# LSTM neighbour aggregation, then edge-conditioned message passing, with layer normalisation

A Trainium2 kernel in raw Bass, and a series of changes to it. Each change is traced through the code, then its result is given.

The kernel first projects 6250 node rows to LSTM gate inputs in DRAM (`gates`). The gpsimd engine then gathers them by index into five slots of `rows`, for 17 steps of 13 node chunks, while the tensor engine transposes them into PSUM and the scalar and vector engines run the cell. A linear layer, a residual and a normalisation follow, and the projected nodes go to DRAM as `table`. Inside `nc.Fori(0, rounds)` gpsimd gathers 832 sender tiles into a four-deep ring, an MLP on the edge attributes weights them, and one-hot matmuls sum them per receiver window into `acc`. Engines are ordered by counting semaphores; those of the loop are listed in `e_sems` and cleared by gpsimd between rounds.

## The inputs

The reference program's inputs, by name, type and shape:

~~~text
x: float32 [6250, 128]
src: int32 [106250]
dst: int32 [106250]
edge_attr_4: float32 [106250, 4]
edge_attr_8: float32 [106250, 8]
L0_gnn_w_ih: float32 [512, 128]
L0_gnn_w_hh: float32 [512, 128]
L0_gnn_b_ih: float32 [512]
L0_gnn_b_hh: float32 [512]
L0_gnn_w_lin: float32 [128, 128]
L0_gnn_b_lin: float32 [128]
L1_gnn_W_up_s: float32 [32, 32]
L1_gnn_W_up_v: float32 [32, 32]
L1_gnn_A1: float32 [8, 64]
L1_gnn_b1: float32 [64]
L1_gnn_A2: float32 [64, 64]
L1_gnn_b2: float32 [64]
L1_gnn_A3: float32 [64, 128]
L1_gnn_W_out_s: float32 [64, 32]
L1_gnn_W_out_v: float32 [64, 32]
~~~

## The kernel

This version passes the check below. Parts that the changes do not touch are left out, as marked.

~~~python
from contextlib import ExitStack
import numpy as np
import concourse.bass as bass
from concourse import mybir
F32 = mybir.dt.float32
F32R = mybir.dt.float32r
I32 = mybir.dt.int32
BF16 = mybir.dt.bfloat16
ALU = mybir.AluOpType
ACT = mybir.ActivationFunctionType
P = 128
NODES, DIM, HID = 6250, 128, 128
EDGES = 106250
STEPS = EDGES // NODES
MUL = 32
NODE_TILES = -(-NODES // P)
NODE_COLS = NODE_TILES * P
LAST_ROWS = NODES - (NODE_TILES - 1) * P
CHUNK = 512
CHUNKS = [(c, min(CHUNK, NODE_COLS - c)) for c in range(0, NODE_COLS, CHUNK)]
NCH = len(CHUNKS)
FOURS = [range(n, min(n + 4, NODE_TILES)) for n in range(0, NODE_TILES, 4)]
WORK = [(t, c) for t in range(STEPS) for c in range(NCH)]
GATES = (0, 2, 1, 3)
SLOTS = 5
GROUP = 8
HALF = GROUP // 2
SUPER = 64
EDGE_TILES = -(-(-(-EDGES // P)) // SUPER) * SUPER
NGROUP = EDGE_TILES // GROUP
NHALF = 2 * NGROUP
QUAD = 64
ROUNDS = NODE_TILES
TURN = NODE_COLS
FAR = 1 << 24
MSG = 2 * P
RING = 4
def window_starts():
    centre = (np.arange(EDGE_TILES) + 0.5) * P * NODES / EDGES
    return np.clip(np.rint((centre - P / 2) / QUAD), 0, (TURN - P) // QUAD).astype(int)
START = window_starts()
WINDOWS = [np.flatnonzero(START == g) for g in np.unique(START)]
NWIN = len(WINDOWS)
FIRST = {int(w[0]): i for i, w in enumerate(WINDOWS)}
LAST = {int(w[-1]): i for i, w in enumerate(WINDOWS)}
WINDOW_OF = {int(tile): i for i, w in enumerate(WINDOWS) for tile in w}
def build(nc, t):
    ctx = ExitStack()
    with ctx:
        def sb(name, shape, dt=F32, scope=ctx):
            return scope.enter_context(nc.sbuf_tensor(name, shape, dt))
        def ps(name, shape, dt=F32, scope=ctx):
            return scope.enter_context(nc.psum_tensor(name, shape, dt))
        def sem(name):
            return ctx.enter_context(nc.semaphore(name))
        x1 = sb("x1", [P, NODE_TILES, DIM])
        dst = sb("dst", [P, EDGE_TILES])
        rel = sb("rel", [P, EDGE_TILES])
        base_row = sb("base_row", [P, EDGE_TILES])
        base_turn = sb("base_turn", [P, EDGE_TILES])
        iota = sb("iota", [P, P])
        src_index = sb("src_index", [P, EDGE_TILES], I32)
        attr = sb("attr", [P, 4, EDGE_TILES])
        ones = sb("ones", [P, P])
        ident = sb("ident", [P, P])
        eps = sb("eps", [P, 1])
        w_up = sb("w_up", [P, P])
        a1 = sb("a1", [P, GROUP * P])
        a2 = sb("a2", [P, P])
        a3 = sb("a3", [P, P])
        b12 = sb("b12", [P, 2])
        w_out = sb("w_out", [P, MSG])
        w_lin = sb("w_lin", [P, P])
        b_lin = sb("b_lin", [P, 1])
        rounds_word = sb("rounds_word", [1, 1], I32)
        stats = sb("stats", [P, NODE_TILES, 6])
        moments = sb("moments", [P, NODE_TILES, 2])
        rstd = sb("rstd", [P, NODE_TILES])
        slot_cols = 4 * 4 * HID
        pool_cols = SLOTS * slot_cols + 2 * CHUNK
        shared = sb("shared", [P, NODE_COLS + pool_cols])
        acc = shared[:, 0:NODE_TILES * MSG].rearrange("p (n f) -> p n f", f=MSG)
        banks = [ps(f"bank{i}", [P, 512]) for i in range(8)]
        s_const = sem("s_const")
        s_wait = [sem(f"s_gather{i}") for i in range(SLOTS)]
        def flat_view(tile):
            return tile[:].rearrange("p a n -> p (a n)")
        def flat(tile, slot):
            return tile[:, slot].rearrange("p a n -> p (a n)")
        def root(act_e, c, s_mom, s_sqrt):
            tiles = slice(FOURS[c][0], FOURS[c][-1] + 1)
            act_e.wait_ge(s_mom, c + 1)
            act_e.activation(rstd[:, tiles], moments[:, tiles, 1], ACT.Sqrt, bias=eps[:]).then_inc(s_sqrt, 1)
        def normalise(dve, residual, s_sum, s_st, s_mom, s_sqrt, s_rstd, s_norm):
            def moments_of(c):
                dve.wait_ge(s_st, c + 1)
                for n in FOURS[c]:
                    last = dve.bn_aggr(moments[:, n, :], stats[:, n, :])
                last.then_inc(s_mom, 1)
            def invert(c):
                tiles = slice(FOURS[c][0], FOURS[c][-1] + 1)
                dve.wait_ge(s_sqrt, c + 1)
                dve.reciprocal(rstd[:, tiles], rstd[:, tiles]).then_inc(s_rstd, 1)
            def stats_of(c):
                dve.wait_ge(s_sum, c + 1)
                for n in FOURS[c]:
                    last = dve.bn_stats(stats[:, n, :], x1[:, n, :])
                last.then_inc(s_st, 1)
            def scale_rows(c):
                dve.wait_ge(s_rstd, c + 1)
                for n in FOURS[c]:
                    last = dve.tensor_scalar(x1[:, n, :], x1[:, n, :], moments[:, n, 0:1], rstd[:, n:n + 1],
                                             ALU.subtract, ALU.mult)
                last.then_inc(s_norm, 1)
            n = len(FOURS)
            for c in range(n + 2):
                if c < n:
                    residual(c)
                if 1 <= c <= n:
                    moments_of(c - 1)
                if c >= 2:
                    invert(c - 2)
                if c < n:
                    stats_of(c)
                if c >= 2:
                    scale_rows(c - 2)
        with ExitStack() as scope:
            cell = shared[:, 0:NODE_COLS]
            pool_of = shared[:, NODE_COLS:NODE_COLS + pool_cols]
            rows = pool_of[:, 0:SLOTS * slot_cols].rearrange("p (s j n) -> p s j n", s=SLOTS, j=4)
            candidate = pool_of[:, SLOTS * slot_cols:pool_cols].rearrange("p (s n) -> p s n", s=2)
            x_t = cell
            in_rows = pool_of[:, 0:8 * CHUNK].rearrange("p (s n) -> p s n", s=8)
# ... lines 134 to 137 left out
            not_below = flat_view(lin_t)[:, 0:EDGE_TILES]
            count = sb("count", [P, 1], scope=scope)
            missed = sb("missed", [1, 1], scope=scope)
            bias2 = sb("bias2", [P, 8], scope=scope)
# ... lines 142 to 150 left out
            inside = up[:].rearrange("p s j d -> p (s j d)")[:, 0:EDGE_TILES]
            s_wts, s_idx, s_rest = sem("s_wts"), sem("s_idx"), sem("s_rest")
            s_xt = [sem(f"s_xt{i}") for i in range(5)]
            s_in, s_sumb, s_set, s_hi_x, s_lo_x = (sem(n) for n in ("s_in", "s_sumb", "s_set", "s_hi_x", "s_lo_x"))
            s_row = [sem("s_row_vector"), sem("s_row_scalar")]
            s_store = [sem(f"s_store{i}") for i in range(8)]
            s_turned, s_gate, s_act = sem("s_turned"), sem("s_gate"), sem("s_act")
            s_cell, s_tanh, s_hidden = sem("s_cell"), sem("s_tanh"), sem("s_hidden")
            s_ig, s_fc, s_prep, s_count = sem("s_ig"), sem("s_fc"), sem("s_prep"), sem("s_count")
            s_split, s_new, s_hi, s_slot = sem("s_split"), sem("s_new"), sem("s_hi"), sem("s_slot")
            first = 4
            parts = [np.arange(first), *np.array_split(np.arange(first, NODE_TILES), 4)]
            def part_cols(i):
                return slice(int(parts[i][0]) * P, int(parts[i][-1] + 1) * P)
# ... lines 165 to 169 left out
            with nc.Block() as block:
                @block.sync
                def _(sp):
                    sp.dma_start(w_ih, t["w_ih"]).then_inc(s_wts, 16)
                    for i in range(len(parts)):
                        sp.dma_start(x_t[:, part_cols(i)], t["x_t"][:, part_cols(i)]).then_inc(s_xt[i], 16)
                    sp.dma_start(dst_int, t["dst"]).then_inc(s_const, 16)
                    sp.dma_start(base_row[:], t["base_row"]).then_inc(s_const, 16)
                    sp.dma_start(base_turn[:], t["base_turn"]).then_inc(s_const, 16)
                    for tile, name in ((w_hh, "w_hh"), (w_lin[:], "w_lin"), (ident[:], "ident"),
                                       (seq_index[:], "seq_index"), (bias2[:], "bias2")):
                        sp.dma_start(tile, t[name]).then_inc(s_idx, 16)
                    for n in range(NODE_TILES):
                        sp.wait_ge(s_row[n % 2], n // 2 + 1)
                        sp.dma_start(t["gates"][n * P:(n + 1) * P, :], in_rows[:, n % 8, :]).then_inc(s_store[n % 8], 16)
                    for i in range(8):
                        sp.wait_ge(s_store[i], 16 * len(range(i, NODE_TILES, 8)))
                @block.gpsimd
                def _(pool):
                    pool.memset(ones[:], 1.0)
                    pool.memset(eps[:], 1e-5).then_inc(s_set, 1)
                    pool.wait_ge(s_set, 1)
                @block.tensor
                def _(pe):
                    for i, part in enumerate(parts):
                        pe.wait_ge(s_lo_x, i + 2)
                        for n in map(int, part):
                            if n >= 8:
                                pe.wait_ge(s_row[n % 2], n // 2 - 3)
                            nodes = slice(n * P, (n + 1) * P)
                            for x, w in ((h_lo, w_hi), (h_hi, w_lo), (h_hi, w_hi)):
                                last = pe.matmul(banks[n % 8][:], x[:, nodes], w[:], start=(x is h_lo),
                                                 stop=(x is h_hi and w is w_hi))
                            last.then_inc(s_in, 1)
                    pe.wait_ge(s_set, 1)
                    pe.wait_ge(s_row[1], NODE_TILES // 2)
                    pe.wait_ge(s_prep, 5)
                    pe.matmul(banks[7][0:1, 0:1], count[:], ones[:, 0:1], start=True, stop=True).then_inc(s_count, 1)
                @block.scalar
                def _(act_e):
                    def high(i):
                        act_e.wait_ge(s_xt[i], 16)
                        act_e.activation(h_hi[:, part_cols(i)], x_t[:, part_cols(i)], ACT.Copy).then_inc(s_hi_x, 1)
                    high(0)
                    high(1)
                    for i, part in enumerate(parts):
                        for n in map(int, part):
                            if n % 2:
                                copy_row(act_e, n, lambda out, bank: act_e.activation(out, bank, ACT.Copy))
                            if n == part[0] and i + 2 < len(parts):
                                high(i + 2)
                @block.vector
                def _(dve):
# ... lines 223 to 232 left out
                    def as_number():
                        dve.wait_ge(s_const, 48)
                        dve.tensor_copy(dst[:], dst_int).then_inc(s_prep, 1)
# ... lines 236 to 245 left out
                    def per_partition():
                        dve.wait_ge(s_prep, 4)
                        dve.tensor_reduce(count[:], inside, mybir.AxisListType.X, ALU.add).then_inc(s_prep, 1)
                    def high_weights():
                        dve.wait_ge(s_idx, 16 * 5)
                        dve.tensor_tensor(bias2[:, 0:4], bias2[:, 0:4], bias2[:, 4:8], ALU.add)
                        dve.tensor_copy(lin_hi[:], w_lin[:]).then_inc(s_split, 1)
                    def low_weights():
                        dve.wait_ge(s_split, 2)
                        dve.tensor_tensor(lin_lo[:], w_lin[:], lin_hi[:].bitcast(F32), ALU.subtract)
                    besides = [as_number, relative, not_before, not_after, per_partition, high_weights, low_weights]
                    for i, part in enumerate(parts):
                        for n in map(int, part):
                            if n % 2 == 0:
                                copy_row(dve, n, dve.tensor_copy)
                                if n >= NODE_TILES // 4 and besides:
                                    besides.pop(0)()
                            if n == part[0] + 1 and i + 2 < len(parts):
                                low(i + 2)
                    for step in besides:
                        step()
                    dve.wait_ge(s_count, 1)
                    dve.tensor_scalar(missed[:], banks[7][0:1, 0:1], float(EDGES), float(ROUNDS - 1),
                                      ALU.is_lt, ALU.mult).then_inc(s_prep, 1)
                    dve.wait_ge(s_prep, 6)
                    dve.tensor_scalar(rounds_word[:], missed[:], 1.0, None, ALU.add).then_inc(s_prep, 1)
                    dve.wait_ge(s_prep, 7)
            with nc.Block() as block:
                @block.sync
                def _(sp):
                    small = [(tile[:], t[name]) for tile, name in (
                        (src_index, "src"), (w_up, "w_up"), (a1, "a1"), (a2, "a2"),
                        (a3, "a3"), (b12, "b12"), (w_out, "w_out"), (b_lin, "b_lin"), (iota, "iota"))]
                    large = [(x1[:, tiles[0]:tiles[-1] + 1, :].rearrange("p a d -> p (a d)"),
                              t["x_nodes"][:, tiles[0] * DIM:(tiles[-1] + 1) * DIM]) for tiles in FOURS]
                    large += [(attr[:, k, :], t["attr4"][:, k * EDGE_TILES:(k + 1) * EDGE_TILES]) for k in range(4)]
                    loads = small + large
                    for i, (tile, source) in enumerate(loads):
                        sp.wait_ge(s_act, 8 * (i + 1))
                        sp.dma_start(tile, source).then_inc(s_rest, 16)
                    sp.wait_ge(s_rest, 16 * len(loads))
                @block.gpsimd
                def _(pool):
                    pool.wait_ge(s_idx, 64)
                    for k, (step, c) in enumerate(WORK):
                        if SLOTS <= k < NCH + SLOTS:
                            pool.wait_ge(s_gate, 4 * (k - SLOTS + 1))
                        elif k >= SLOTS:
                            pool.wait_ge(s_turned, k - SLOTS + 1 - NCH)
                        c0, width = CHUNKS[c]
                        for j in range(width // P):
                            col = (c0 // P + j) * STEPS + step
                            pool.indirect_dma_start(
                                out=rows[:, k % SLOTS, j, :], out_offset=None, in_=t["gates"],
                                in_offset=bass.IndirectOffsetOnAxis(ap=seq_index[:, col:col + 1], axis=0),
                            ).then_inc(s_wait[k % SLOTS], 16)
                @block.tensor
                def _(pe):
                    def turn_gate(k, q):
                        step, c = WORK[k]
                        bank, cols = banks[4 * (k % 2) + q], slice(GATES[q] * HID, (GATES[q] + 1) * HID)
                        if k >= 2 and q == 0:
                            if k - 2 < NCH:
                                pe.wait_ge(s_cell, k - 1)
                            else:
                                pe.wait_ge(s_ig, k - 1 - NCH)
                        if k >= 2 and q == 2:
                            if k - 2 < NCH:
                                pe.wait_ge(s_act, 4 * (k - 2) + 3)
                            else:
                                pe.wait_ge(s_cell, k - 1)
                        if k >= 2 and q == 3:
                            pe.wait_ge(s_hidden, k - 1)
                        for j in range(CHUNKS[c][1] // P):
                            last = pe.matmul(bank[:, j * P:(j + 1) * P], rows[:, k % SLOTS, j, cols], ident[:],
                                             is_transpose=True, start=(j == 0), stop=False,
                                             skip_group_check=True)
                        if step == 0:
                            last.then_inc(s_gate, 1)
                        elif q == 3:
                            last.then_inc(s_turned, 1)
                    def from_hidden(k, q):
                        c0, width = CHUNKS[WORK[k][1]]
                        bank, cols = banks[4 * (k % 2) + q], slice(GATES[q] * HID, (GATES[q] + 1) * HID)
                        for w, h in ((w_lo, h_hi), (w_hi, h_lo), (w_hi, h_hi)):
                            last = pe.matmul(bank[:, 0:width], w[:, cols], h[:, c0:c0 + width],
                                             start=False, stop=(w is w_hi and h is h_hi),
                                             skip_group_check=True)
                        last.then_inc(s_gate, 1)
                    landed = [0] * SLOTS
                    pe.wait_ge(s_idx, 64)
                    for k, (step, c) in enumerate(WORK):
                        c0, width = CHUNKS[c]
                        landed[k % SLOTS] += 16 * (width // P)
                        pe.wait_ge(s_wait[k % SLOTS], landed[k % SLOTS])
                        turn_gate(k, 0)
                        turn_gate(k, 1)
# ... lines 343 to 352 left out
                def _(act_e):
                    def tanh_cell(k):
                        c0, width = CHUNKS[WORK[k][1]]
                        act_e.wait_ge(s_cell, k + 1)
                        if k >= 2:
                            act_e.wait_ge(s_new, k - 1)
                        act_e.activation(tanh_c[:, k % 2, 0:width], cell[:, c0:c0 + width],
                                         ACT.Tanh).then_inc(s_tanh, 1)
                    for k, (step, c) in enumerate(WORK):
                        width = CHUNKS[c][1]
                        for q, gate in enumerate(GATES):
                            n = 4 * k + q
                            if q == 2 and k:
                                tanh_cell(k - 1)
                            values = banks[n % 8][:, 0:width]
                            act_e.wait_ge(s_gate, n + 1)
                            act_e.activation(candidate[:, k % 2, 0:width] if gate == 2 else values, values,
                                             ACT.Tanh if gate == 2 else ACT.Sigmoid,
                                             bias=bias2[:, gate:gate + 1]).then_inc(s_act, 1)
                    tanh_cell(len(WORK) - 1)
# ... lines 373 to 423 left out
            x1t = tanh_c[:].rearrange("p a (b d) -> p a b d", d=P)
            s_po, s_sum, s_st, s_mom, s_sqrt, s_rstd, s_norm = (sem(n) for n in (
                "s_po", "s_sum", "s_st", "s_mom", "s_sqrt", "s_rstd", "s_norm"))
            s_lin, s_back = sem("s_lin"), sem("s_back")
            s_x1t, s_x1c, s_upp, s_up = (sem(n) for n in ("s_x1t", "s_x1c", "s_upp", "s_up"))
            s_table = [sem(f"s_table{i}") for i in range(2)]
            s_zero = sem("s_zero")
            with nc.Block() as block:
                @block.gpsimd
                def _(pool):
                    pool.memset(shared[:, 0:NODE_TILES * MSG], 0.0).then_inc(s_zero, 1)
                    pool.wait_ge(s_zero, 1)
                @block.tensor
                def _(pe):
# ... lines 438 to 445 left out
                    def turn_back(c):
# ... lines 447 to 452 left out
                        last.then_inc(s_back, 1)
                    def turn(c):
                        pe.wait_ge(s_norm, c + 1)
                        if c >= 2:
# ... lines 457 to 468 left out
                    for c in range(len(FOURS) + 5):
# ... lines 470 to 473 left out
                        if 4 <= c < len(FOURS) + 4:
                            turn(c - 4)
                        if 5 <= c:
                            project(c - 5)
                @block.vector
                def _(dve):
                    def residual(c):
                        tiles = FOURS[c]
                        here = x1[:, tiles[0]:tiles[-1] + 1, :]
                        dve.wait_ge(s_back, c + 1)
                        dve.tensor_tensor(here, here, banks[6 + c % 2][:, 0:P * len(tiles)].rearrange(
                            "p (a d) -> p a d", d=P), ALU.add).then_inc(s_sum, 1)
                    normalise(dve, residual, s_sum, s_st, s_mom, s_sqrt, s_rstd, s_norm)
                @block.scalar
                def _(act_e):
                    def copy_linear(c):
                        width = P * len(FOURS[c])
                        act_e.wait_ge(s_po, c + 1)
                        if c >= 2:
                            act_e.wait_ge(s_back, c - 1)
                        act_e.activation(lin_t[:, c % 2, 0:width], banks[c % 2][:, 0:width], ACT.Identity,
                                         bias=b_lin[:]).then_inc(s_lin, 1)
                    def copy_turned(c):
                        width = P * len(FOURS[c])
                        act_e.wait_ge(s_x1t, c + 1)
                        if c >= 2:
                            act_e.wait_ge(s_upp, c - 1)
                        act_e.activation(flat(x1t, c % 2)[:, 0:width], banks[2 + c % 2][:, 0:width],
                                         ACT.Copy).then_inc(s_x1c, 1)
                    def copy_projected(c):
                        width = P * len(FOURS[c])
                        act_e.wait_ge(s_upp, c + 1)
                        if c >= 2:
                            act_e.wait_ge(s_table[c % 2], 16 * (c // 2))
                        act_e.activation(flat(up, c % 2)[:, 0:width], banks[4 + c % 2][:, 0:width], ACT.Copy,
                                         scale=float(1 / np.sqrt(np.float32(MUL)))).then_inc(s_up, 1)
                    for c in range(len(FOURS) + 5):
                        if c < len(FOURS):
                            copy_linear(c)
                        if 2 <= c < len(FOURS) + 2:
                            root(act_e, c - 2, s_mom, s_sqrt)
                        if 4 <= c < len(FOURS) + 4:
                            copy_turned(c - 4)
                        if 5 <= c:
                            copy_projected(c - 5)
                @block.sync
                def _(sp):
                    for c, tiles in enumerate(FOURS):
                        sp.wait_ge(s_up, c + 1)
                        sp.dma_start(t["table"][tiles[0] * P:(tiles[-1] + 1) * P, :].rearrange("(a p) d -> p a d", p=P),
                                     up[:, c % 2, 0:len(tiles), :]).then_inc(s_table[c % 2], 16)
                    for i in range(2):
                        sp.wait_ge(s_table[i], 16 * len(range(i, len(FOURS), 2)))
        feats = sb("feats", [P, 2, 512])
        h1 = sb("h1", [P, 2, 512])
        h2 = sb("h2", [P, 2, 512])
        sender = sb("sender", [P, 4, HALF, P])
        msg = sb("msg", [P, RING, HALF, 8, MUL])
        side = sb("side", [P, 2, HALF, 3, MUL])
        select = sb("select", [P, RING, HALF, P])
        wrap = sb("wrap", [P, EDGE_TILES])
        e_rel, e_turn = sem("e_rel"), sem("e_turn")
        e_feats = [sem("e_feats0"), sem("e_feats1")]
        e_gather = [sem(f"e_gather{i}") for i in range(4)]
        e_p1, e_h1, e_p2, e_h2, e_w, e_scaled = (sem(n) for n in ("e_p1", "e_h1", "e_p2", "e_h2", "e_w", "e_scaled"))
        e_sel, e_msg, e_half, e_acc = (sem(n) for n in ("e_sel", "e_msg", "e_half", "e_acc"))
        e_side, e_free, e_next = (sem(n) for n in ("e_side", "e_free", "e_next"))
        e_sems = [e_rel, e_turn, *e_feats, *e_gather, e_p1, e_h1, e_p2, e_h2, e_w, e_scaled,
                  e_sel, e_msg, e_half, e_acc, e_side, e_free, e_next]
        mlp_bank, weight_bank, scaled_bank, acc_bank = banks[0], banks[1:3], banks[3:5], banks[5:7]
        slot_bank = banks[7][:, 0:P].rearrange("p (j n) -> p j n", j=1)
        rounds = nc.values_load(rounds_word[0:1, 0:1], min_val=1, max_val=ROUNDS)
        with nc.Fori(0, rounds):
            with nc.Block() as block:
                @block.sync
                def _(sp):
                    for s in range(EDGE_TILES // SUPER):
                        if s >= 2:
                            sp.wait_ge(e_p1, GROUP * (s - 1))
                        sp.dma_start(feats[:, s % 2, :], t["attr8"][s]).then_inc(e_feats[s % 2], 16)
                @block.gpsimd
                def _(pool):
                    for hg in range(NHALF):
                        if hg >= 4:
                            pool.wait_ge(e_msg, hg - 3)
                        for j in range(HALF):
                            tile = hg * HALF + j
                            pool.indirect_dma_start(
                                out=sender[:, hg % 4, j, :], out_offset=None, in_=t["table"],
                                in_offset=bass.IndirectOffsetOnAxis(ap=src_index[:, tile:tile + 1], axis=0),
                            ).then_inc(e_gather[hg % 4], 16)
                @block.tensor
                def _(pe):
                    def mlp1(g):
                        if g >= NGROUP:
                            return
                        s, b = divmod(g, SUPER // GROUP)
                        if b == 0:
                            pe.wait_ge(e_feats[s % 2], 16 * (s // 2 + 1))
                        if g:
                            pe.wait_ge(e_h2, g)
                        pe.matmul(mlp_bank[:], a1[:, b * P:(b + 1) * P], feats[:, s % 2, :],
                                  start=True, stop=True).then_inc(e_p1, 1)
                    def mlp2(g):
                        if g >= NGROUP:
                            return
                        pe.wait_ge(e_h1, g + 1)
                        pe.matmul(mlp_bank[:], a2[:], h1[:, g % 2, :], start=True, stop=True).then_inc(e_p2, 1)
                    def mlp3(hg):
                        if hg >= NHALF:
                            return
                        g, half = divmod(hg, 2)
                        if half == 0:
                            pe.wait_ge(e_h2, g + 1)
                        if hg >= 2:
                            pe.wait_ge(e_scaled, 2 * (hg - 1))
                        for j in range(HALF):
                            channels = slice(64 * half, 64 * half + 64)
                            last = pe.matmul(weight_bank[hg % 2][:, j * P:(j + 1) * P],
                                             h2[channels, g % 2, j * P:(j + 1) * P],
                                             a3[channels, :], start=True, stop=True)
                        last.then_inc(e_w, 1)
                    def sum_receivers(hg):
                        if hg < 0:
                            return
                        pe.wait_ge(e_sel, hg + 1)
                        pe.wait_ge(e_msg, hg + 1)
                        for j in range(HALF):
                            tile = hg * HALF + j
                            i = WINDOW_OF[tile]
                            if tile in FIRST and i >= 2:
                                pe.wait_ge(e_acc, i - 1)
                            last = pe.matmul(acc_bank[i % 2][:, 0:MSG], select[:, hg % RING, j, :],
                                             msg[:, hg % RING, j].rearrange("p k u -> p (k u)"),
                                             start=(tile in FIRST), stop=(tile in LAST))
                        last.then_inc(e_half, 1)
                    for g in range(2):
# ... lines 611 to 622 left out
                def _(act_e):
                    def silu1(g):
                        if g >= NGROUP:
                            return
                        act_e.wait_ge(e_p1, g + 1)
                        if g >= 2:
                            act_e.wait_ge(e_p2, g - 1)
                        act_e.activation(h1[:, g % 2, :], mlp_bank[:], ACT.Silu, bias=b12[:, 0:1]).then_inc(e_h1, 1)
                    def silu2(g):
                        if g >= NGROUP:
                            return
                        act_e.wait_ge(e_p2, g + 1)
                        if g >= 2:
                            act_e.wait_ge(e_w, 2 * (g - 1))
                        act_e.activation(h2[:, g % 2, :], mlp_bank[:], ACT.Silu, bias=b12[:, 1:2]).then_inc(e_h2, 1)
                    def by_attributes(pair):
                        hg, i = divmod(pair, 2)
                        w = weight_bank[hg % 2][:].rearrange("p (j v r u) -> p j v r u", j=HALF, v=2, r=2)
                        wy = scaled_bank[i][:].rearrange("p (j v k u) -> p j v k u", j=2, v=2, k=4)
                        act_e.wait_ge(e_w, hg + 1)
                        if pair >= 2:
                            act_e.wait_ge(e_free, pair - 1)
                        for j in range(2):
                            tile = hg * HALF + 2 * i + j
                            for k in range(4):
                                last = act_e.activation(wy[:, j, :, k, :], w[:, 2 * i + j, :, min(k, 1), :], ACT.Copy,
                                                        scale=attr[:, k, tile:tile + 1])
                        last.then_inc(e_scaled, 1)
                    for g in range(2):
                        silu1(g)
                        silu2(g)
                    for g in range(NGROUP):
                        by_attributes(4 * g)
                        by_attributes(4 * g + 1)
                        silu1(g + 2)
                        by_attributes(4 * g + 2)
                        by_attributes(4 * g + 3)
                        silu2(g + 2)
                @block.vector
                def _(dve):
                    dve.tensor_copy(slot_bank[:, 0], iota[:]).then_inc(e_rel, 1)
                    dve.wait_ge(e_rel, 1)
                    def selections(hg):
                        if hg >= NHALF:
                            return
                        if hg >= RING:
                            dve.wait_ge(e_half, hg - RING + 1)
                        dve.tensor_tensor(select[:, hg % RING], slot_bank.to_broadcast([P, HALF, P]),
                                          rel[:, hg * HALF:(hg + 1) * HALF].rearrange("p (j n) -> p j n", n=1)
                                          .to_broadcast([P, HALF, P]), ALU.is_equal).then_inc(e_sel, 1)
                    def products(pair):
                        hg, i = divmod(pair, 2)
                        tiles = slice(2 * i, 2 * i + 2)
                        m, along = msg[:, hg % RING, tiles], side[:, hg % 2, tiles]
                        row = sender[:, hg % 4, tiles].rearrange("p j (k u) -> p j k u", k=4)
                        wy = scaled_bank[i][:].rearrange("p (j v k u) -> p j v k u", j=2, v=2, k=4)
                        dve.wait_ge(e_scaled, pair + 1)
                        dve.tensor_tensor(along, row[:, :, 1:4, :], wy[:, :, 1, 1:4, :], ALU.mult).then_inc(e_side, 1)
                        dve.tensor_tensor(m[:, :, 0:4], row[:, :, 0:1, :].to_broadcast([P, 2, 4, MUL]), wy[:, :, 0],
# ... lines 682 to 684 left out
                    def messages(hg):
                        dve.wait_ge(e_gather[hg % 4], 16 * HALF * (hg // 4 + 1))
                        products(2 * hg)
                        products(2 * hg + 1)
# ... lines 689 to 691 left out
                    def add_window(i):
                        start = QUAD * int(START[WINDOWS[i][0]])
                        block, turn = divmod(start, P)
                        dve.wait_ge(e_half, int(WINDOWS[i][-1]) // HALF + 1)
                        if i:
                            dve.wait_ge(e_acc, i)
                        pieces = {0: [(0, P, 0)], 64: [(64, P, 0), (0, 64, 1)]}[turn]
                        for low, high, after in pieces:
                            here = acc[low:high, block + after, :]
# ... lines 701 to 704 left out
                    for hg in range(NHALF):
                        messages(hg)
                        selections(hg + 1)
                        while done < NWIN and WINDOWS[done][-1] < (hg - 1) * HALF:
                            add_window(done)
                            done += 1
# ... lines 711 to 713 left out
            with nc.Block() as block:
                @block.sync
                def _(sp):
                    sums = shared[:, 0:NODE_TILES * MSG]
                    turned = t["turned"]
                    with sp.If(rounds > 1):
                        sp.dma_start(turned, sums).then_inc(e_turn, 16)
                        sp.wait_ge(e_turn, 16)
                        sp.dma_start(sums[:, 0:(NODE_TILES - 1) * MSG], turned[:, MSG:]).then_inc(e_turn, 16)
                        sp.dma_start(sums[:, (NODE_TILES - 1) * MSG:], turned[:, 0:MSG]).then_inc(e_turn, 16)
                        sp.wait_ge(e_turn, 48)
            with nc.Block() as block:
                @block.gpsimd
                def _(pool):
                    with pool.If(rounds > 1):
# ... lines 729 to 748 left out
                        pool.wait_ge(e_next, 11)
                        pool.dma_reset(range(e_gather[0].num, e_gather[3].num + 1))
                        for s in e_sems:
                            pool.sem_clear(s)
        sums_t = sb("sums_t", [P, 2, 2, CHUNK])
        f_po, f_sum, f_mom, f_sqrt, f_rstd, f_norm, f_st, f_out, f_w, f_turn, f_low, f_high = (sem(n) for n in (
            "f_po", "f_sum", "f_mom", "f_sqrt", "f_rstd", "f_norm", "f_st", "f_out", "f_w", "f_turn", "f_low", "f_high"))
        scale = float(1 / np.sqrt(np.float32(2 * MUL))) / 10.0
        with nc.Block() as block:
            @block.tensor
            def _(pe):
                def turn(c):
                    if c >= 2:
                        pe.wait_ge(f_low, c - 1)
                        pe.wait_ge(f_high, c - 1)
                    for h in range(2):
                        for j, n in enumerate(FOURS[c]):
                            last = pe.transpose(banks[2 * (c % 2) + h][:, j * P:(j + 1) * P],
                                                acc[:, n, h * P:(h + 1) * P], ident[:])
                    last.then_inc(f_turn, 1)
                def project(c):
                    pe.wait_ge(f_low, c + 1)
                    pe.wait_ge(f_high, c + 1)
                    if c >= 2:
                        pe.wait_ge(f_sum, c - 1)
                    for j in range(len(FOURS[c])):
                        out, cols = banks[4 + c % 2][:, j * P:(j + 1) * P], slice(j * P, (j + 1) * P)
                        pe.matmul(out, sums_t[:, c % 2, 0, cols], w_out[:, 0:P], start=True, stop=False)
                        last = pe.matmul(out, sums_t[:, c % 2, 1, cols], w_out[:, P:2 * P], start=False, stop=True)
                    last.then_inc(f_po, 1)
                turn(0)
                pe.wait_ge(f_w, 1)
                for c in range(len(FOURS)):
                    if c + 1 < len(FOURS):
                        turn(c + 1)
                    project(c)
            @block.vector
            def _(dve):
                def copy_high(c):
                    width = P * len(FOURS[c])
                    dve.wait_ge(f_turn, c + 1)
                    if c >= 2:
                        dve.wait_ge(f_po, c - 1)
                    dve.tensor_copy(sums_t[:, c % 2, 1, 0:width], banks[2 * (c % 2) + 1][:, 0:width]).then_inc(f_high, 1)
                def residual(c):
                    tiles = FOURS[c]
                    here = x1[:, tiles[0]:tiles[-1] + 1, :].rearrange("p a d -> p (a d)")
                    if c + 1 < len(FOURS):
                        copy_high(c + 1)
                    dve.wait_ge(f_po, c + 1)
                    dve.scalar_tensor_tensor(here, banks[4 + c % 2][:, 0:P * len(tiles)], scale, here,
                                             ALU.mult, ALU.add).then_inc(f_sum, 1)
                view = w_out[3 * MUL:P, P:2 * P]
                dve.tensor_scalar(view, view, float(1 / np.sqrt(np.float32(3))), None, ALU.mult).then_inc(f_w, 1)
                copy_high(0)
                normalise(dve, residual, f_sum, f_st, f_mom, f_sqrt, f_rstd, f_norm)
            @block.scalar
            def _(act_e):
                def copy_low(c):
                    width = P * len(FOURS[c])
                    act_e.wait_ge(f_turn, c + 1)
                    if c >= 2:
                        act_e.wait_ge(f_po, c - 1)
                    act_e.activation(sums_t[:, c % 2, 0, 0:width], banks[2 * (c % 2)][:, 0:width],
                                     ACT.Copy).then_inc(f_low, 1)
                copy_low(0)
                for c in range(len(FOURS)):
                    if c + 1 < len(FOURS):
                        copy_low(c + 1)
                    root(act_e, c, f_mom, f_sqrt)
            @block.sync
            def _(sp):
                for c, tiles in enumerate(FOURS):
                    sp.wait_ge(f_norm, c + 1)
                    whole = [n for n in tiles if n < NODE_TILES - 1]
                    if whole:
                        sp.dma_start(t["out"][whole[0] * P:(whole[-1] + 1) * P, :].rearrange("(a p) d -> p a d", p=P),
                                     x1[:, whole[0]:whole[-1] + 1, :]).then_inc(f_out, 16)
                full = NODE_TILES - 1
                sp.dma_start(t["out"][full * P:NODES, :], x1[0:LAST_ROWS, full, :]).then_inc(f_out, 16)
                sp.wait_ge(f_out, 16 * (1 + -(-full // 4)))
def lay_out(i):
# ... lines 831 to 841 left out
    a["attr8"] = (np.pad(i["edge_attr_8"], ((0, epad), (0, 0)))
                  .reshape(EDGE_TILES // SUPER, SUPER // GROUP, 2, HALF, P, 8)
                  .transpose(0, 1, 2, 5, 3, 4).reshape(EDGE_TILES // SUPER, P, HALF * P))
    a["w_ih"] = i["L0_gnn_w_ih"].T
    a["w_hh"] = i["L0_gnn_w_hh"].T
# ... lines 847 to 881 left out
def kernel(**inputs):
# ... lines 883 to 886 left out
    t = {k: nc.dram_tensor(k + "_in", v.shape, mybir.dt.from_np(v.dtype), kind="ExternalInput").ap()
         for k, v in arrays.items()}
    t["table"] = nc.dram_tensor("table", (NODE_COLS, P), F32, kind="Internal").ap()
    t["gates"] = nc.dram_tensor("gates", (NODE_COLS, 4 * HID), F32, kind="Internal").ap()
    t["turned"] = nc.dram_tensor("turned", (P, NODE_TILES * MSG), F32, kind="Internal").ap()
    t["out"] = nc.dram_tensor("out", (NODES, DIM), F32, kind="ExternalOutput").ap()
# ... lines 893 to 896 left out
~~~

## The check

Each version is built for the chip and then run in the instruction-level simulator with its race detector on. The run must end, and the outputs must be finite and agree with the reference within bounds. A version can fail by a data race (a PSUM bank conflict among them), a semaphore race, a deadlock, NaN or inf, wrong values, a read of memory that it has not written, or a refusal by the build. The simulator fills memory that was never written with NaN and refuses most reads of bytes that still belong to an earlier tile.

## Change 1, to the kernel above

~~~diff
--- before.py
+++ after.py
@@ -72,6 +72,7 @@
         w_out = sb("w_out", [P, MSG])
         w_lin = sb("w_lin", [P, P])
         b_lin = sb("b_lin", [P, 1])
+        pace = sb("pace", [P, P])
         rounds_word = sb("rounds_word", [1, 1], I32)
         stats = sb("stats", [P, NODE_TILES, 6])
         moments = sb("moments", [P, NODE_TILES, 2])
@@ -299,6 +300,7 @@
                                 out=rows[:, k % SLOTS, j, :], out_offset=None, in_=t["gates"],
                                 in_offset=bass.IndirectOffsetOnAxis(ap=seq_index[:, col:col + 1], axis=0),
                             ).then_inc(s_wait[k % SLOTS], 16)
+                            pool.memset(pace[:], 0.0)
                 @block.tensor
                 def _(pe):
                     def turn_gate(k, q):
@@ -562,6 +564,7 @@
                                 out=sender[:, hg % 4, j, :], out_offset=None, in_=t["table"],
                                 in_offset=bass.IndirectOffsetOnAxis(ap=src_index[:, tile:tile + 1], axis=0),
                             ).then_inc(e_gather[hg % 4], 16)
+                            pool.memset(pace[:], 0.0)
                 @block.tensor
                 def _(pe):
                     def mlp1(g):
~~~

The change adds a buffer `pace` and has the gpsimd engine memset it after every indirect gather, in the `rows` loop and in the `sender` loop, with no semaphore on the memset. Two things are to be checked: whether successive memsets of `pace` need no wait between them to be ordered, and whether the `s_wait` and `e_gather` counts still stand for the gathers alone.

At `k = 0` Pool issues the gather and the memset of `j = 0`, then the gather and the memset of `j = 1`. Both memsets cover all of `pace`, 128 partitions by 128 columns. The `j` loop holds no `wait_ge`, and `pool.memset(pace[:], 0.0)` carries no `then_inc`, so no line there waits for it. The Trainium skill's GPSIMD page says that completion gates only what waits on an instruction's semaphore and does not hold back the next Pool instruction. The memset of `j = 1` therefore writes bytes of an earlier write with no wait that orders the two.

Each gather adds 16 to `s_wait[k % SLOTS]` or `e_gather[hg % 4]`, and the memset adds nothing. Four gathers still make the 64 that `landed` and `16 * HALF` expect, so the counts stand.

The break is the second memset of the `rows` loop; the `sender` loop repeats the pattern later. A chip would not be harmed, since both writes store 0.0 and nothing reads `pace`, but the pair is a data race on `pace`.

Verdict: it fails with a data race.

Result: the version failed with a data race.

~~~text
RaceCondition: Single-core race (core 0)
WRITE(pace) without proper synchronization with prior op WRITE(pace) which is Pool instruction #8, but this WRITE is only synchronized with Pool instructions through #6.
Prior Instruction I-641 :  PL Memset out=[dt.float32@pace_set:[[128, 128], [1, 128]]] mode=Const constant=0 
Current Instruction I-645 :  PL Memset out=[dt.float32@pace_set:[[128, 128], [1, 128]]] mode=Const constant=0 
~~~

## Change 2, to the kernel above

~~~diff
--- before.py
+++ after.py
@@ -23,6 +23,7 @@
 WORK = [(t, c) for t in range(STEPS) for c in range(NCH)]
 GATES = (0, 2, 1, 3)
 SLOTS = 5
+LEAD = 3
 GROUP = 8
 HALF = GROUP // 2
 SUPER = 64
@@ -287,6 +288,7 @@
                 @block.gpsimd
                 def _(pool):
                     pool.wait_ge(s_idx, 64)
+                    begun = []
                     for k, (step, c) in enumerate(WORK):
                         if SLOTS <= k < NCH + SLOTS:
                             pool.wait_ge(s_gate, 4 * (k - SLOTS + 1))
@@ -295,6 +297,10 @@
                         c0, width = CHUNKS[c]
                         for j in range(width // P):
                             col = (c0 // P + j) * STEPS + step
+                            if len(begun) >= LEAD:
+                                slot = begun[-LEAD]
+                                pool.wait_ge(s_wait[slot], 16 * begun[:len(begun) - LEAD + 1].count(slot))
+                            begun.append(k % SLOTS)
                             pool.indirect_dma_start(
                                 out=rows[:, k % SLOTS, j, :], out_offset=None, in_=t["gates"],
                                 in_offset=bass.IndirectOffsetOnAxis(ap=seq_index[:, col:col + 1], axis=0),
@@ -558,6 +564,9 @@
                             pool.wait_ge(e_msg, hg - 3)
                         for j in range(HALF):
                             tile = hg * HALF + j
+                            if tile >= 2:
+                                turn, rank = divmod((tile - 2) // HALF, 4)
+                                pool.wait_ge(e_gather[rank], 16 * (HALF * turn + (tile - 2) % HALF + 1))
                             pool.indirect_dma_start(
                                 out=sender[:, hg % 4, j, :], out_offset=None, in_=t["table"],
                                 in_offset=bass.IndirectOffsetOnAxis(ap=src_index[:, tile:tile + 1], axis=0),
~~~

The change makes the gpsimd engine wait, before issuing a gather, for an earlier one: three back in the `rows` loop, two back in the `sender` loop. Two things are to be checked: whether each `s_wait[slot]` threshold can be reached only through the gathers it counts, and whether each `e_gather[rank]` threshold can be reached only once the gather of `tile - 2` has landed.

At `k = 0` the gathers of `j = 0`, `1` and `2` go out unpaced, and all three add 16 to `s_wait[0]`. Before `j = 3`, `begun[-LEAD]` is slot 0 and `begun[:1].count(0)` is 1, so Pool waits for `s_wait[0]` to reach 16 while up to 48 can arrive. The Trainium skill's DMA page says that the 16 come singly from engines that finish independently, and that a later DMA on the same semaphore can fill an earlier one's count. Fifteen from the first gather and one from the third also make 16. The value does not stand for the first gather, and this wait is a semaphore race.

In the `sender` loop, `tile = 2` waits for `e_gather[0]` to reach 16 with the gathers of tiles 0 and 1 both issued, 32 in all. Thresholds 32 and 48 fail likewise; only multiples of 64 are full sums. This second fault sits in a later block, so the first is met first.

A chip would keep its data, because the tensor engine still waits for the full `landed`; the new waits guard nothing.

Verdict: it fails with a semaphore race.

Result: the version failed with a semaphore race.

~~~text
SemaphoreRace: Pool (I-649) waits for semaphore $101 s_gather0 >= 16, which can be met by Pool (I-640) (incremented it to 16) and also by Pool (I-646) (incremented it to 48): on hardware the wait may pass after either.
~~~

## Change 3, to the kernel above

~~~diff
--- before.py
+++ after.py
@@ -72,6 +72,7 @@
         w_out = sb("w_out", [P, MSG])
         w_lin = sb("w_lin", [P, P])
         b_lin = sb("b_lin", [P, 1])
+        pace = sb("pace", [P, P])
         rounds_word = sb("rounds_word", [1, 1], I32)
         stats = sb("stats", [P, NODE_TILES, 6])
         moments = sb("moments", [P, NODE_TILES, 2])
@@ -82,6 +83,7 @@
         acc = shared[:, 0:NODE_TILES * MSG].rearrange("p (n f) -> p n f", f=MSG)
         banks = [ps(f"bank{i}", [P, 512]) for i in range(8)]
         s_const = sem("s_const")
+        s_pace = sem("s_pace")
         s_wait = [sem(f"s_gather{i}") for i in range(SLOTS)]
         def flat_view(tile):
             return tile[:].rearrange("p a n -> p (a n)")
@@ -287,6 +289,7 @@
                 @block.gpsimd
                 def _(pool):
                     pool.wait_ge(s_idx, 64)
+                    paced = 0
                     for k, (step, c) in enumerate(WORK):
                         if SLOTS <= k < NCH + SLOTS:
                             pool.wait_ge(s_gate, 4 * (k - SLOTS + 1))
@@ -299,6 +302,10 @@
                                 out=rows[:, k % SLOTS, j, :], out_offset=None, in_=t["gates"],
                                 in_offset=bass.IndirectOffsetOnAxis(ap=seq_index[:, col:col + 1], axis=0),
                             ).then_inc(s_wait[k % SLOTS], 16)
+                            if paced:
+                                pool.wait_ge(s_pace, paced)
+                            pool.memset(pace[:], 0.0).then_inc(s_pace, 1)
+                            paced += 1
                 @block.tensor
                 def _(pe):
                     def turn_gate(k, q):
@@ -532,13 +539,13 @@
         side = sb("side", [P, 2, HALF, 3, MUL])
         select = sb("select", [P, RING, HALF, P])
         wrap = sb("wrap", [P, EDGE_TILES])
-        e_rel, e_turn = sem("e_rel"), sem("e_turn")
+        e_rel, e_turn, e_pace = sem("e_rel"), sem("e_turn"), sem("e_pace")
         e_feats = [sem("e_feats0"), sem("e_feats1")]
         e_gather = [sem(f"e_gather{i}") for i in range(4)]
         e_p1, e_h1, e_p2, e_h2, e_w, e_scaled = (sem(n) for n in ("e_p1", "e_h1", "e_p2", "e_h2", "e_w", "e_scaled"))
         e_sel, e_msg, e_half, e_acc = (sem(n) for n in ("e_sel", "e_msg", "e_half", "e_acc"))
         e_side, e_free, e_next = (sem(n) for n in ("e_side", "e_free", "e_next"))
-        e_sems = [e_rel, e_turn, *e_feats, *e_gather, e_p1, e_h1, e_p2, e_h2, e_w, e_scaled,
+        e_sems = [e_rel, e_turn, e_pace, *e_feats, *e_gather, e_p1, e_h1, e_p2, e_h2, e_w, e_scaled,
                   e_sel, e_msg, e_half, e_acc, e_side, e_free, e_next]
         mlp_bank, weight_bank, scaled_bank, acc_bank = banks[0], banks[1:3], banks[3:5], banks[5:7]
         slot_bank = banks[7][:, 0:P].rearrange("p (j n) -> p j n", j=1)
@@ -558,6 +565,9 @@
                             pool.wait_ge(e_msg, hg - 3)
                         for j in range(HALF):
                             tile = hg * HALF + j
+                            if tile >= 2:
+                                turn, rank = divmod((tile - 2) // HALF, 4)
+                                pool.wait_ge(e_gather[rank], 16 * (HALF * turn + (tile - 2) % HALF + 1))
                             pool.indirect_dma_start(
                                 out=sender[:, hg % 4, j, :], out_offset=None, in_=t["table"],
                                 in_offset=bass.IndirectOffsetOnAxis(ap=src_index[:, tile:tile + 1], axis=0),
~~~

The change follows each `rows` gather with a memset of `pace` chained through `s_pace`, makes each `sender` gather wait on `e_gather` for the gather two tiles back, and adds `e_pace` to `e_sems`. Two things are to be checked: whether every memset of `pace` is ordered after the previous one by `s_pace`, and whether each `e_gather[rank]` threshold proves that gather `tile - 2` has landed.

In the `rows` loop `paced` counts the memsets already issued, and each of them adds 1 to `s_pace`. When `pool.wait_ge(s_pace, paced)` runs, exactly `paced` increments exist, so it passes only after all earlier memsets have completed. That chain covers all 17 × 49 = 833 memsets. The `sender` loop writes no `pace`, and `e_pace` is listed but never raised, so this place holds.

In the `sender` loop tiles 0 to 3 belong to `hg = 0` and all add 16 to `e_gather[0]`. At `tile = 2`, `divmod((tile - 2) // HALF, 4)` gives `turn` 0 and `rank` 0, and the threshold is 16 × (0 + 0 + 1) = 16. The gathers of tiles 0 and 1 are both under way by then, so the semaphore can climb to 32. Each gather's 16 arrive singly from 16 independent DMA engines; twelve from tile 0 and four from tile 1 reach 16 with tile 0 unfinished.

The wait can thus be met by either gather, a semaphore race at its first use. On a chip no value suffers: `messages` waits for all 64, and nothing rests on the early wait.

Verdict: it fails with a semaphore race.

Result: the version failed with a semaphore race.

~~~text
SemaphoreRace: Pool (I-17971) waits for semaphore $165 e_gather0 >= 16, which can be met by Pool (I-17965) (incremented it to 16) and also by Pool (I-17968) (incremented it to 32): on hardware the wait may pass after either.
~~~
